# A change to a kernel

A Trainium2 kernel in raw Bass. Each change is traced through the code before it is run; then its result is given, and at the end why.

## The inputs

From the reference program:

~~~python
kernel_name = 'mk_gps_d1_gnn_r8_47cd07'
~~~

The reference program's inputs, by name, type and shape:

~~~text
x: float32 [6250, 256]
src: int32 [106250]
dst: int32 [106250]
edge_attr_256: float32 [106250, 256]
L0_gnn_weights: float32 [512, 256]
L0_gnn_h_bias: float32 [256]
L0_mix_w_qkv: float32 [256, 768]
L0_mix_b_qkv: float32 [768]
L0_mix_kln_g: float32 [32]
L0_mix_kln_b: float32 [32]
L0_mix_vln_g: float32 [32]
L0_mix_vln_b: float32 [32]
L0_mix_w1: float32 [256, 256]
L0_mix_b1: float32 [256]
L0_mix_w2: float32 [256, 256]
L0_mix_b2: float32 [256]
L0_ffn_Wr: float32 [256, 8]
L0_ffn_br: float32 [8]
L0_ffn_W1: float32 [8, 256, 512]
L0_ffn_b1: float32 [8, 512]
L0_ffn_W2: float32 [8, 512, 256]
L0_ffn_b2: float32 [8, 256]
L0_ffn_gamma: float32 [256]
L0_ffn_beta: float32 [256]
~~~

## The kernel

This version passes the check below. Parts that the changes do not touch are left out, as marked.

~~~python
from contextlib import ExitStack
import concourse.bass as bass
from concourse import mybir
ALU = mybir.AluOpType
ACT = mybir.ActivationFunctionType
AX = mybir.AxisListType.X
F32 = mybir.dt.float32
F32R = mybir.dt.float32r
I32 = mybir.dt.int32
U32 = mybir.dt.uint32
ds = bass.ds
P = 128
N = 6250
D = 256
E = 106250
KC = D // P
TN = 125
NT = N // TN
CN = 2 * TN
NC = NT // 2
CW = 256
W = 32
ST = P // W
TS = 3
SE = P * TS
GT = ST * TS
GE = P * GT
FS = E // SE
FULL = FS * SE
FRESH = E - FULL
NS = FS + 1
NG = -(-NS // ST)
NQ = NG * TS
COLS = NS * TS
assert (NG - 1) * ST + 1 == NS
RS = 6
RC = 4
RN = RC * CN
PLANES = 2 * KC + 1
PASSES = NT
HEADS = 8
HC = D // HEADS
GR = 2 * HEADS
EX = 8
F = 512
FC = 2 * F // P
EPS = 1e-5
CAPACITY = float(-(-N * 5 // (4 * EX)))
# ... lines 49 to 54 stand in the diff
KV0 = 2
FOLD = KV0 + 2 * NT + 4
DONE = [min(NG, -(-(((c + 1) * CN * E) // (N * SE) + 4) // ST)) for c in range(NC)]
FIRST = -(-(FOLD + 10) // TS)
FIN = []
LAST = NC - 1
for c in range(LAST):
    FIN.append(max(DONE[c] + 2, FIN[-1] + 1 if c else 0, FIRST + 1 - (-6 * c // 5)))
MIX = []
for c in range(NC):
    MIX.append(max(TS * FIRST - 3 + TS * 6 * c // 5, TS * (FIN[c - XC] + 5) if c >= XC else 0))
STEPS = FIN[-1] + 4
assert MIX[0] >= FOLD + 7 and all(m <= TS * g - 3 for m, g in zip(MIX, FIN + [NG])) and len(set(MIX)) == NC
REFILLS = NC - RC + 1
EMPTIED = [min(sum(d + 1 <= g for d in DONE), REFILLS) for g in range(NG)]
assert len(set(DONE)) == NC and all(EMPTIED[g] >= min(sum(d <= g for d in DONE[:-1]) - 1, REFILLS) for g in range(NG))
assert DONE[LAST] == NG and DONE[LAST - 1] == NG - 2 and FIN[-1] == NG and FIN[-2] == NG - 3 and MIX[LAST] + 3 < TS * (NG - 1)
MASKED = 1.0e6
def wait_past(eng, semaphore, value):
    if not (isinstance(value, int) and value <= 0):
        eng.wait_ge(semaphore, value)
def gps_layer(nc, x, src_l, dst_l, edges, wgnn, hbias, wkv_l, wq_t, bkv_l, bq_l, kln_g, kln_b, vln_g, vln_b,
              w1, b1_l, w2, b2, wr, br, fw1, fb1_l, fw2, fb2, gamma, beta, out):
    ctx = ExitStack()
    with ctx:
        def alloc(stack):
            return lambda name, shape, dt=F32: stack.enter_context(nc.sbuf_tensor(name, shape, dt))
        def sem(name):
            return ctx.enter_context(nc.semaphore(name))
        table = nc.dram_tensor("xn_table", [N, D], F32, kind="Internal").ap()
        base_d = nc.dram_tensor("base_rows", [N, D], F32, kind="Internal").ap()
        xt_d = nc.dram_tensor("xt_cols", [NC, P, KC * CN], F32, kind="Internal").ap()
        sb = alloc(ctx)
        ident = sb("ident", [P, P])
        ones = sb("ones", [P, P])
        r2 = sb("r2", [TN, NT])
        nmr2 = sb("nmr2", [TN, NT])
        x2 = sb("x2", [TN, NT, D])
        half = sb("half", [TN, BLK])
        ok_i = sb("ok_i", [1, 1], I32)
        wr_sb = sb("wr_sb", [P, KC, EX])
        mean_c = sb("mean_c", [P, KC])
        mean_p = sb("mean_p", [P, KC, LAST])
        xle = sb("xle", [TN, 2, D])
        xte = sb("xte", [P, 2, KC, CN])
        rt = sb("rt", [1, 16, EX])
        rs = sb("rs", [1, 16])
        top_i = sb("top_i", [1, EX], U32)
        sums = ExitStack()
        sbs = alloc(sums)
        acc = sbs("acc", [P, PLANES, RN + W])
        edge_phase = ExitStack()
        sbe = alloc(edge_phase)
        ring = sbe("ring", [P, RS, ST, 2 * D])
        s32 = sbe("s32", [P, 3, GT, W])
        pair = sbe("pair", [P, ST, W])
        counts = sbe("counts", [P, 2, P], F32R)
        ones_r = sbe("ones_r", [P, P], F32R)
        iota = sbe("iota", [P, P])
        rel = sbe("rel", [P, COLS])
        src_sb = sbe("src_sb", [P, COLS], I32)
        idx = sbe("idx", [P, GT], I32)
        bwide = sbe("bwide", [P, NS])
        brow = sbe("brow", [1, NS], I32)
        okc = sbe("okc", [P, 8])
        nrm = sbe("nrm", [TN, 2])
        nrmc = sbe("nrmc", [P, 1])
        st6n = sbe("st6n", [TN, 2, 6])
        mvn = sbe("mvn", [TN, 2, 2])
        ven = sbe("ven", [TN, 2])
        sdn = sbe("sdn", [TN, 2])
        fl = sbe("fl", [P, 2 * D])
        fl_t = sbe("fl_t", [P, 4, P])
        wg = sbe("wg", [P, 4, D])
        lns = sbe("lns", [P, 4, HC])
        lncol = sbe("lncol", [P, 1])
        bq = sbe("bq", [P, KC])
        b1c = sbe("b1c", [P, KC])
        bm = sbe("bm", [P, KC])
        brows = sbe("brows", [TN, D])
# ... lines 135 to 143 left out
        st6g = sbe("st6g", [P, RAW * ST, 6])
        mvg = sbe("mvg", [P, RAW * ST, 2])
        veg = sbe("veg", [P, RAW * ST])
        sdg = sbe("sdg", [P, RAW * ST])
        rg = sbe("rg", [P, RAW * ST])
        nmrg = sbe("nmrg", [P, RAW * ST])
# ... lines 150 to 189 left out
        xl = sbx("xl", [TN, 2, 2, D])
        xf_hi = sbx("xf_hi", [P, KC, CW], F32R)
        xf_lo = sbx("xf_lo", [P, KC, CW], F32R)
        h32 = sbx("h32", [P, FC, CW])
        h_hi = sbx("h_hi", [P, 2, FC, CW], F32R)
        h_lo = sbx("h_lo", [P, 2, FC, CW], F32R)
        xlb = sbx("xlb", [TN, 2, 2, D])
        xb = sbx("xb", [TN, 2, 2, D])
        o_sb = sbx("o_sb", [TN, 2, 2, D])
        res = sbx("res", [TN, 2, 2, D])
        st6x = sbx("st6x", [TN, 2, 6])
        mvx = sbx("mvx", [TN, 2, 2])
        vex = sbx("vex", [TN, 2, 2])
        nmx = sbx("nmx", [TN, 2, 2])
        rx = sbx("rx", [TN, 2, 2])
        bnx = sbx("bnx", [TN, 2, 2])
        bank = [ctx.enter_context(nc.psum_tensor(f"bank{b}", [P, 512], F32)) for b in range(2)]
        ps_t = ctx.enter_context(nc.psum_tensor("ps_t", [P, 1024], F32))
        bank += [ps_t[:, 0:512], ps_t[:, 512:1024]]
        bank += [ctx.enter_context(nc.psum_tensor(f"bank{b}", [P, 512], F32)) for b in range(4, 8)]
        ps_seg = [bank[0], bank[1]]
        ps_y, ps_f, ps_xt, ps_kv, ps_acc = bank[3:8]
        DEG = P
        sum_row = kvn[0:1, :, :].rearrange("p a (b d) -> p (a b) d", d=D)
        x_all = x2
        floor = fl[0:1, 0:NS]
        laps = kvn[:, :, :].rearrange("p a d -> p (a d)")[0:1, 0:2 * NS].rearrange("p (a s) -> p a s", a=2)
        planes = ps_t[:, 0:PLANES * P].rearrange("p (c n) -> p c n", c=PLANES)
        ring_flat = ring[:, :, :, :].rearrange("p r s d -> p (r s d)")
        dst_i = wg[:, :, :].rearrange("p c n -> p (c n)")[:, 0:COLS].bitcast(I32)
        rel_tmp = wstage[:, :, :].rearrange("p c n -> p (c n)")[:, 0:COLS]
        rel_s = rel[:, :].rearrange("p (s k) -> p s k", k=TS)
        ge32 = ring_flat[:, 0:GT * D].rearrange("p (k d) -> p k d", d=D)
        gx32 = ring_flat[:, GT * D:2 * GT * D].rearrange("p (k d) -> p k d", d=D)
        ghot = ring_flat[:, 2 * GT * D:2 * GT * D + GT * P].rearrange("p (k n) -> p k n", n=P)
        def wide(ap, n, m):
            return ap.unsqueeze(2).broadcast_to([ap.shape[0], n, m])
        s_dst, s_src, s_wkv, s_par = (sem(f"s_{n}") for n in ("dst", "src", "wkv", "par"))
        s_w2, s_rw, s_fb = s_wkv, s_src, s_par
        W2, ROUTER, FFN_ROWS = 16 * 2 + 16, 16 + 32, 16 * 11 + 16 * 6
        s_load = [sem(f"s_load{b}") for b in range(NB)]
        s_x = s_load
        s_st, s_mv, s_vx0, s_sx0, s_rc0, s_r1, s_xn, s_xnp, s_tab, s_zero = (sem(f"s_{n}") for n in (
            "st", "mv", "vx0", "sx0", "rc0", "r1", "xn", "xnp", "tab", "zero"))
        s_gst, s_gmv, s_gve, s_gsd, s_grc, s_gr, s_raw = (sem(f"s_{n}") for n in ("gst", "gmv", "gve", "gsd", "grc", "gr", "raw"))
        s_id, s_const, s_iota, s_mask, s_d, s_dp, s_rel, s_wprep, s_ok, s_lap = (sem(f"s_{n}") for n in (
            "id", "const", "iota", "mask", "d", "dp", "rel", "wprep", "ok", "lap"))
        s_tile, s_part, s_mean, s_lne, s_ltr, s_lxe = s_gve, s_gsd, s_grc, s_gr, s_iota, s_lap
        TILE, PART, MEAN, LNE, LTR, LXE = 2, 2, 2, 2, 2, N // RN + 1
        s_lte, LTE = s_tab, 32 * NB
        s_e, s_gat = ([sem(f"s_{n}{u}") for u in range(RS)] for n in ("e", "gat"))
        s_hot, s_pr, s_cnt, s_seg, s_fl, s_tp, s_acc = (sem(f"s_{n}") for n in ("hot", "pr", "cnt", "seg", "fl", "tp", "acc"))
        s_xm = [sem(f"s_xm{u}") for u in range(XN)]
        s_row = [sem(f"s_row{u}") for u in range(XC)]
        s_xt, s_xev, s_kvp, s_xc, s_sq, s_ve, s_sd, s_kd, s_kvn, s_ks, s_kva = (
            sem(f"s_{n}") for n in ("xt", "xev", "kvp", "xc", "sq", "ve", "sd", "kd", "kvn", "ks", "kva"))
        s_c, s_cp, s_cs = (sem(f"s_{n}") for n in ("c", "cp", "cs"))
        s_hp, s_hg, s_mp, s_b1, s_bs = (sem(f"s_{n}") for n in ("hp", "hg", "mp", "b1", "bs"))
        s_sums, s_br = (sem(f"s_{n}") for n in ("sums", "br"))
        s_ge, s_gi, s_gg, s_gv, s_gp, s_pa, s_pp, s_pv, s_carry = (sem(f"s_{n}") for n in (
            "ge", "gi", "gg", "gv", "gp", "pa", "pp", "pv", "carry"))
        s_prj, s_park, s_emp, s_spill, s_deg, s_pn, s_ps, s_sqd, s_nrm, s_x2, s_fs, s_fv, s_sdn, s_nrm2, s_r2, s_ne, s_tr, s_xe = (sem(f"s_{n}") for n in (
            "prj", "park", "emp", "spill", "deg", "pn", "ps", "sqd", "nrm", "x2", "fs", "fv", "sdn", "nrm2", "r2", "ne", "tr", "xe"))
        s_te = [sem(f"s_te{u}") for u in range(2)]
        s_rd, s_rp, s_ra, s_rm, s_top = (sem(f"s_{n}") for n in ("rd", "rp", "ra", "rm", "top"))
        s_fw1, s_fw2 = s_load[0:2], s_load[2:4]
        FW = 32 + 16
        s_b2w, s_w1h, s_w1l, s_w2s, s_w2h, s_w2l, s_bp = (sem(f"s_{n}") for n in (
            "b2w", "w1h", "w1l", "w2s", "w2h", "w2l", "bp"))
        s_xl2, s_xlb, s_xb, s_g2, s_od, s_rn, s_res, s_out = ([sem(f"s_{n}{u}") for u in range(2)] for n in (
            "xl2", "xlb", "xb", "g2", "od", "rn", "res", "out"))
        s_tl = [sem(f"s_tl{u}") for u in range(2)]
        s_xfh, s_xfl, s_g1, s_gel, s_hh, s_hl, s_xs, s_vx, s_rx, s_bnx, s_rg = (sem(f"s_{n}") for n in (
            "xfh", "xfl", "g1", "gel", "hh", "hl", "xs", "vx", "rx", "bnx", "rg"))
        block = ctx.enter_context(nc.Block())
        TABLE_DONE = 32 * NB
        def strips(t):
            return range(ST) if t < NG - 1 else range(1)
        def column(t, j, i):
            return (t * ST + j) * TS + i
# ... lines 270 to 275 stand in the diff
            return ST * t
        def kv_at(q, lag):
            n, r = divmod(q - KV0 - lag, 2)
            return n if r == 0 and 0 <= n < NT else None
        def mix_at(q, lag):
            return MIX.index(q - lag) if q - lag in MIX else None
        def fin_at(t, lag):
            return FIN.index(t - lag) if t - lag in FIN else None
        def done_at(t, lag):
            return DONE.index(t - lag) if t - lag in DONE else None
        def ring_columns(c):
            return (c % RC) * CN
        def xslot(n):
            return n % NC % XC
        def mix_rows(c):
            return 16 * (c // XN + 1)
        def x_in(c):
            return 32 * (c // XC) + 16
        def base_out(c):
            return 32 * (c // XC) + 32
        def stored(n):
            c = n % NC
            return 32 * (c // XC + 1) if n < NC else 32 * len(range(xslot(c), NC, XC)) + 16 * (c // XC + 1)
        def mixes_turned(q):
            return sum(m <= q for m in MIX)
        def turns_before(q):
            return sum(TS * (g + 2) + 2 < q for g in FIN)
        PER_PASS = (NG - 1) * GT + TS
        GE_PASS = 16 * (NG - 1) + 32
        def verdict(eng):
            eng.wait_ge(s_rel, 1)
            return eng.value_load(ok_i[0:1, 0:1], min_val=0, max_val=1)
        def general(eng, ok, group, start=None, end=None, before=None, after=None):
            with eng.If(ok < 1):
                if before is not None:
                    before()
                with eng.Fori(0, PASSES) as k:
                    if start is not None:
                        start(k)
                    with eng.Fori(0, NG - 1) as g:
                        group(k * NG + g, k, g, GT)
                    group(k * NG + (NG - 1), k, NG - 1, TS)
                    if end is not None:
                        end(k)
                if after is not None:
                    for n in range(NC, 2 * NC):
                        after(n)
        def chunks(eng, step):
            for c in range(2):
                step(c, c, 0)
            with eng.Fori(1, NC // 2 - 1) as i:
                for u in range(2):
                    step(i * 2 + u, u, i)
            for c in range(NC - 3, NC):
                step(c, c % 2, c // 2)
        @block.sync
        def _(sp):
            by_node = lambda a: a.rearrange("(p t) d -> p t d", t=NT)
            sp.dma_start(src_sb[:, :], src_l).then_inc(s_src, 16)
            sp.dma_start(dst_i, dst_l).then_inc(s_dst, 16)
            for b in range(NB):
                for a, z in ((0, 112), (112, TN)):
                    sp.dma_start(x_all[a:z, b * BLK:(b + 1) * BLK, :], by_node(x)[a:z, b * BLK:(b + 1) * BLK, :]).then_inc(s_x[b], 16)
            for b in range(NB):
                sp.wait_ge(s_xn, (BLK - BLK_DVE) * (b + 1))
                sp.wait_ge(s_xnp, BLK_DVE * (b + 1))
                for a, z in ((0, 112), (112, TN)):
                    sp.dma_start(by_node(table)[a:z, b * BLK:(b + 1) * BLK, :], x_all[a:z, b * BLK:(b + 1) * BLK, :]).then_inc(s_tab, 16)
            def edge_load(q):
                t, i = divmod(q, TS)
                u = q % RS
                wait_past(sp, s_seg, q - RS + 1)
                if t < NG - 1:
                    rows = edges[t * GE:(t + 1) * GE, :].rearrange("(j p k) d -> p j k d", p=P, k=TS)[:, :, i, :]
                    sp.dma_start(ring[:, u, :, D:2 * D], rows).then_inc(s_e[u], 16)
                else:
                    rows = edges[FULL + i:E:TS, :]
                    sp.dma_start(ring[0:rows.shape[0], u, 0, D:2 * D], rows).then_inc(s_e[u], 16)
            def mix_load(c):
                pair = lambda a: a[c * CN:(c + 1) * CN, :].rearrange("(t p) d -> p t d", p=TN)
# ... lines 356 to 388 left out
            def group(it, k, g, width):
# ... lines 390 to 393 left out
                else:
                    whole = FRESH // TS
                    sp.dma_start(ge32[0:whole, 0:TS, :].rearrange("p i d -> p (i d)"),
                                 edges[FULL:FULL + whole * TS, :].rearrange("(p i) d -> p (i d)", i=TS)).then_inc(s_ge, 16)
                    sp.dma_start(ge32[whole:whole + 1, 0:FRESH - whole * TS, :], edges[FULL + whole * TS:E, :].unsqueeze(0)).then_inc(s_ge, 16)
# ... lines 399 to 402 left out
                sp.dma_start(xch[:, xslot(n), :, :], base_d[c * CN:(c + 1) * CN, :].rearrange("(t p) d -> p t d", p=TN)).then_inc(s_row[xslot(n)], 16)
                if n == 2 * NC - 1:
                    for c in range(NC):
                        sp.wait_ge(s_row[xslot(c)], stored(NC + c))
                    for u in range(2):
                        sp.wait_ge(s_te[u], 16 * len(range(u, 2 * LAST, 2)))
            general(sp, ok, group, after=again)
            sp.wait_ge(s_sums, 1)
            def fetch_turned(c):
                if c < LAST:
                    sp.wait_ge(s_te[c % 2], 16 * (c // 2 + 1))
                else:
                    sp.wait_ge(s_lte, LTE + 16)
                wait_past(sp, s_xfl, c - 1)
                sp.dma_start(xtl[:, c % 2, :, :], xt_d[c, :, :].rearrange("p (o n) -> p o n", o=KC)).then_inc(s_tl[c % 2], 16)
            fetch_turned(0)
            for c in range(NC - XC, NC):
                sp.wait_ge(s_row[xslot(c)], stored(c))
            for u in range(2):
                sp.wait_ge(s_te[u], 16 * len(range(u, LAST, 2)))
            fetch_turned(1)
            sp.wait_ge(s_top, 1)
            chosen = [sp.value_load(top_i[0:1, j:j + 1], min_val=0, max_val=EX - 1) for j in range(2)]
            for j, e in enumerate(chosen):
                sp.dma_start(fw1_st[:, j, :, :], fw1[ds(e, 1), :, :].rearrange("e (c p) f -> p (e c) f", p=P)).then_inc(s_fw1[j], 16)
            for j, e in enumerate(chosen):
                sp.dma_start(fb1c[:, j * (FC // 2):(j + 1) * (FC // 2)],
                             fb1_l[ds(e, 1), :, :].rearrange("e p f -> p (e f)")).then_inc(s_fb, 16)
                sp.dma_start(fb2r[0:1, j, :], fb2[ds(e, 1), :]).then_inc(s_fb, 16)
            for j, e in enumerate(chosen):
                sp.dma_start(fw2_st[:, j, :, :], fw2[ds(e, 1), :, :].rearrange("e (f p) d -> p (e f) d", p=P)).then_inc(s_fw2[j], 16)
            sp.dma_start(grow[:, :], gamma.partition_broadcast(TN)).then_inc(s_fb, 16)
            sp.dma_start(berow[:, :], beta.partition_broadcast(TN)).then_inc(s_fb, 16)
            def store(c):
                rows = out[c * CN:(c + 1) * CN, :].rearrange("(t p) d -> p t d", p=TN)
                sp.wait_ge(s_res[c % 2], c // 2 + 1)
                sp.dma_start(rows, res[:, c % 2, :, :]).then_inc(s_out[c % 2], 16)
            fetch_turned(2)
            for c in range(NC):
                if c + 3 < NC:
                    fetch_turned(c + 3)
                store(c)
            sp.wait_ge(s_out[0], 16 * (NC - NC // 2))
            sp.wait_ge(s_out[1], 16 * (NC // 2))
        @block.gpsimd
        def _(pool):
            pool.memset(ident[:, :], 0.0).then_inc(s_id, 1)
            pool.memset(zcol0[:, :], 0.0).then_inc(s_const, 1)
            pool.memset(ones[:, :], 1.0).then_inc(s_const, 1)
            pool.wait_ge(s_id, 1)
            pool.affine_select(out=ident[:, :], in_=ident[:, :], compare_op=ALU.not_equal, fill=1.0, base=0,
                               pattern=[[-1, P]], channel_multiplier=1).then_inc(s_id, 1)
            pool.memset(ones_r[:, :].bitcast(F32), 1.0).then_inc(s_const, 1)
            pool.memset(half[:, :], -0.5).then_inc(s_const, 1)
            pool.memset(tab_in[:, :], 1.0).then_inc(s_const, 1)
            pool.iota(iota_i[:, :], [[1, P]], base=0, channel_multiplier=0).then_inc(s_iota, 1)
            pool.memset(block_mask[:, :], 0.0).then_inc(s_mask, 1)
            pool.wait_ge(s_mask, 1)
            for j in range(P // HC):
                pool.memset(block_mask[j * HC:(j + 1) * HC, j * HC:(j + 1) * HC], 1.0 / N).then_inc(s_mask, 1)
            pool.wait_ge(s_mask, 1 + P // HC)
            pool.memset(xt[:, :, :, :], 0.0).then_inc(s_const, 1)
            edges_of = [0] + [min(ST * d, NS) for d in DONE[:-1]] + [NS]
            for c in range(NC):
                pool.memset(floor[0:1, edges_of[c]:edges_of[c + 1]], float(CN * c)).then_inc(s_const, 1)
            def gather(to, index, done, rows=table):
                pool.indirect_dma_start(
                    out=to, out_offset=None, in_=rows,
                    in_offset=bass.IndirectOffsetOnAxis(ap=index, axis=0),
                ).then_inc(done, 16)
            pool.wait_ge(s_src, 16)
            for q in range(RAW):
                t, i = divmod(q, TS)
                for j in range(ST):
                    c = column(t, j, i)
                    gather(ring[:, q, j, 0:D], src_sb[:, c:c + 1], s_gat[q], x)
            ok = verdict(pool)
            pool.wait_ge(s_tab, TABLE_DONE)
            for q in range(RAW, NQ):
                t, i = divmod(q, TS)
# ... lines 483 to 488 stand in the diff
                pool.sem_inc(s_carry, 1)
                pool.tensor_copy(idx[:, 0:width], src_sb[:, ds(g * GT, width)]).then_inc(s_gi, 1)
                pool.wait_ge(s_gi, it + 1)
                pool.sem_inc(s_carry, 1)
                for c in range(width):
                    gather(gx32[:, c, :], idx[:, c:c + 1], s_gg)
            def end(k):
                pool.wait_ge(s_gp, (k + 1) * NG + 1)
                pool.sem_inc(s_carry, 1)
                pool.inc_swdge_sem([s_gg], [16 * PER_PASS], mode="sub")
            general(pool, ok, group, end=end)
            pool.wait_ge(s_sums, 1)
            pool.wait_ge(s_top, 1)
            pool.wait_ge(s_b2w, 1)
            pool.wait_ge(s_fb, FFN_ROWS)
            def residual(c, u, i):
                pool.wait_ge(s_xl2[u], i * 2 + 2)
                wait_past(pool, s_od[u], i)
                pool.tensor_tensor(xlb[:, u, :, :], xl[:, u, :, :], b2w[:, :].unsqueeze(1).broadcast_to([TN, 2, D]),
                                   ALU.add).then_inc(s_xlb[u], 1)
            def step(c, u, i):
                if not (isinstance(c, int) and c + 1 >= NC):
                    residual(c + 1, 1 - u, i + u)
                wait_past(pool, s_res[u], i)
                pool.tensor_tensor(xb[:, u, :, :], x2[:, ds(c * 2, 2), :], berow[:, :].unsqueeze(1).broadcast_to([TN, 2, D]),
                                   ALU.add).then_inc(s_xb[u], 1)
                pool.wait_ge(s_vx, c * 2 + 2)
                wait_past(pool, s_bnx, c)
                pool.tensor_tensor(rx[:, u, :], vex[:, u, :], half[:, 0:2], ALU.pow).then_inc(s_rx, 1)
                pool.wait_ge(s_rx, c + 1)
                pool.tensor_tensor(bnx[:, u, :], nmx[:, u, :], rx[:, u, :], ALU.mult).then_inc(s_bnx, 1)
            residual(0, 0, 0)
            chunks(pool, step)
        @block.scalar
        def _(act):
            def copy(o, i):
                return nc.scalar.activation(o, i, ACT.Copy)
            def empty(a, z):
                return copy(acc[:, :, a:z], zcol0[:, :].unsqueeze(2).broadcast_to([P, PLANES, z - a]))
            act.wait_ge(s_const, 1)
            empty(0, RN + W).then_inc(s_zero, 1)
            act.wait_ge(s_const, 6 + NC)
            nc.scalar.activation(tab_in[:, 1:2], tab_in[:, 0:1], ACT.Sqrt)
            def block_roots(b):
                act.wait_ge(s_vx0, b + 1)
                nc.scalar.activation(sdx[:, b % 2, :], ve[:, b % 2, :], ACT.Sqrt).then_inc(s_sx0, 1)
            block_roots(0)
            for b in range(NB):
                act.wait_ge(s_r1, b + 1)
                for j in range(BLK - BLK_DVE):
                    t = b * BLK + j
                    if j == BLK - BLK_DVE - 1 and b + 1 < NB:
                        block_roots(b + 1)
                    nc.scalar.activation(x_all[:, t, :], x_all[:, t, :], ACT.Identity, bias=nmr1[:, t:t + 1],
                                         scale=r1[:, t:t + 1]).then_inc(s_xn, 1)
            for h in range(2):
                tiles = slice(h * RAW * ST // 2, (h + 1) * RAW * ST // 2)
                act.wait_ge(s_gve, h + 1)
                nc.scalar.activation(sdg[:, tiles], veg[:, tiles], ACT.Sqrt).then_inc(s_gsd, 1)
                act.wait_ge(s_gr, h + 1)
                for k in range(tiles.start, tiles.stop):
                    q, j = divmod(k, ST)
                    nc.scalar.activation(ring[:, q, j, 0:D], ring[:, q, j, 0:D], ACT.Identity, bias=nmrg[:, k:k + 1],
                                         scale=rg[:, k:k + 1]).then_inc(s_raw, 1)
            ok = verdict(act)
            def evict(t):
                act.wait_ge(s_seg, TS * (t + 1))
                wait_past(act, s_tp, t)
                copy(fl[:, :], ps_seg[t % 2][:, :]).then_inc(s_fl, 1)
            def degree_roots(c):
                act.wait_ge(s_nrm, 2 * c + 1)
                nc.scalar.activation(nrm[:, :], nrm[:, :], ACT.Sqrt).then_inc(s_sqd, 1)
            def park(c):
                act.wait_ge(s_prj, c + 1)
                act.wait_ge(s_nrm, 2 * c + 2)
                act.wait_ge(s_xt, 2 * c + 2)
                if c == 0:
                    act.wait_ge(s_tab, TABLE_DONE)
                for j in range(2):
                    parked = nc.scalar.activation(x2[:, 2 * c + j, :], ps_f[0:TN, j * D:(j + 1) * D], ACT.Copy, scale=nrm[:, j:j + 1])
# ... lines 569 to 630 left out
            for q in range(TS * STEPS):
                t, i = divmod(q, TS)
                if i == 0 and 1 <= t <= NG:
                    evict(t - 1)
                if i == 0 and t == NG:
# ... lines 636 to 638 left out
                if i == 2 and done_at(t, 1) is not None and t < NG - 1:
# ... lines 640 to 664 left out
            def flush(k):
                act.wait_ge(s_gp, k * NG + (NG + 1))
# ... lines 667 to 745 left out
        def _(pe):
# ... lines 747 to 755 left out
            def strip_sums(q):
                t, i = divmod(q, TS)
                u = q % RS
# ... lines 759 to 762 left out
                if q < RAW:
                    pe.wait_ge(s_raw, ST * (q + 1))
                else:
                    pe.wait_ge(s_gat[u], arrived(q))
                for j in strips(t):
# ... lines 768 to 770 left out
            def transposes(t, projected):
                n = W * len(strips(t))
# ... lines 773 to 899 left out
            for q in range(TS * (NG - 1)):
                t, i = divmod(q, TS)
# ... lines 902 to 922 left out
            for q in range(TS * (NG - 1), NQ):
                strip_sums(q)
            transposes(NG - 2, LAST - 1)
# ... lines 926 to 928 left out
            transposes(NG - 1, LAST)
# ... lines 930 to 1015 left out
        def _(v):
# ... lines 1017 to 1037 left out
            def raw_stats(h):
                tiles = slice(h * RAW * ST // 2, (h + 1) * RAW * ST // 2)
                for k in range(tiles.start, tiles.stop):
                    q, j = divmod(k, ST)
                    if j == 0:
                        v.wait_ge(s_gat[q], arrived(q))
# ... lines 1044 to 1049 left out
            def raw_scales(h):
                tiles = slice(h * RAW * ST // 2, (h + 1) * RAW * ST // 2)
# ... lines 1052 to 1114 left out
            def one_hot(t):
                m = TS * len(strips(t))
# ... lines 1117 to 1121 left out
            def strip_counts(t):
                m = len(strips(t))
# ... lines 1124 to 1147 left out
            def sums(t):
                bases = [v.value_load(brow[0:1, t * ST + j:t * ST + j + 1], min_val=0, max_val=RN) for j in strips(t)]
# ... lines 1150 to 1270 left out
            for q in range(TS * STEPS):
                t, i = divmod(q, TS)
                if i == 0 and t + 1 < NG:
                    one_hot(t + 1)
                if i == 2 and t + 1 < NG:
# ... lines 1276 to 1290 left out
                if i == 2 and 1 <= t <= NG:
# ... lines 1292 to 1303 left out
            def start(k):
                v.wait_ge(s_gp, k * NG + 1)
# ... lines 1306 to 1312 left out
            def end(k):
                v.wait_ge(s_gp, k * NG + (NG + 1))
# ... lines 1315 to 1323 left out
            def before():
# ... lines 1325 to 1331 left out
            general(v, ok, group, start, end, before, again)
# ... lines 1333 to 1480 left out
~~~

## The check

Each version is built for the chip and then run in the instruction-level simulator with its race detector on. The run must end, and the outputs must be finite and agree with the reference within bounds. A version can fail by a data race, a semaphore race, a deadlock, NaN or inf, wrong values, a read of memory that it has not written, or a refusal by the build. The simulator fills memory that was never written with NaN and refuses most reads of bytes that still belong to an earlier tile. The race detector takes semaphore waits and drains, with what follows from them, as order. Queue order serves between TensorE's matmuls and transposes, except in the row-tile case below; on another engine it does not order a compute instruction's write after an earlier compute instruction's read, whatever the distance. It also counts as data races, when nothing orders them, two engines on one PSUM bank and 32-partition quadrant, reads included; two matmuls from different row tiles of one tiling mode into one bank and quadrant; and two Pool instructions in which different Q7 cores both read or both write the same 16 partitions, the cores being counted from each operand's start partition. A wait on an engine's compute instruction covers its earlier compute instructions. Most reads of SBUF or PSUM bytes last written under another tensor's name are refused, padding included.

## Change 1, to the kernel above

~~~diff
--- before.py
+++ after.py
@@ -49,6 +49,7 @@
 BLK = 10
 BLK_DVE = 2
 RAW = RS
+AHEAD = 3
 NB = NT // BLK
 XN = 2
 XC = 6
@@ -270,6 +271,10 @@
         def arrived(q):
             u = q % RS
             return 16 * sum(len(strips(p // TS)) for p in range(u, q + 1, RS))
+        def landed(g):
+            whole = ST * TS * (NG - 1)
+            q, j = divmod(g, ST) if g < whole else (TS * (NG - 1) + g - whole, 0)
+            return q % RS, arrived(q) - 16 * (len(strips(q // TS)) - 1 - j)
         def loaded(q):
             return 16 * (q // RS + 1)
         def strips_before(t):
@@ -483,6 +488,9 @@
                 wait_past(pool, s_seg, q - RS + 1)
                 for j in strips(t):
                     c = column(t, j, i)
+                    before = ST * q + j - AHEAD if t < NG - 1 else ST * TS * (NG - 1) + i - AHEAD
+                    u, count = landed(before)
+                    pool.wait_ge(s_gat[u], count)
                     gather(ring[:, q % RS, j, 0:D], src_sb[:, c:c + 1], s_gat[q % RS])
             def group(it, k, g, width):
                 pool.wait_ge(s_gp, it + 1)
~~~

### Trace

1. The diff in order.
   - Hunk 1 adds `AHEAD = 3`.
   - Hunk 2 adds `landed(g)`, which maps gather number g to a semaphore index `q % RS` and a count.
   - Hunk 3 adds, before each gather with q >= RAW, `pool.wait_ge(s_gat[u], count)` on the gather three earlier. It touches the six semaphores `s_gat`, the Pool queue and the names `before`, `u`, `count`. No buffer, PSUM bank or shape changes.

2. Constants. ST = 4 and TS = 3, so SE = 384 and FS = 106250 // 384 = 276. FULL = 105984, FRESH = 266, NS = 277, NG = 70, NQ = 210 and RS = RAW = 6. Slots q = 0..206 have four gathers each and q = 207..209 have one. `whole` = 4*3*69 = 828.

3. Is the numbering right at the start? For q=6, j=0, `before` = 24+0-3 = 21, and `divmod(21, 4)` = (5, 1). u = 5, `arrived(5)` = 64, and the count is 64 - 16*(4-1-1) = 32. That is the value if the first two gathers of slot 5 finish in order, so the arithmetic matches the intent.

4. A middle trip, q=100, with u = 4 for q itself.
   - j=0: before = 397, giving slot 99, j=1, `arrived(99)` - 32.
   - j=1: before = 398, giving slot 99, j=2, `arrived(99)` - 16.
   - j=2: before = 399, giving slot 99, j=3, the full count.
   - j=3: before = 400, giving slot 100, j=0, `arrived(100)` - 48.

5. The tail, t=69. For i=0,1,2, before = 825, 826, 827, which is slot 206 with j = 1, 2, 3. u = 2, and `arrived(206)` = 16*4*35 = 2240. The counts are 2208, 2224 and 2240. The branch `g < whole` is always taken, so the numbering never indexes outside the range.

6. Can a new wait hang? Each one names a gather already issued by Pool, and the requested count never exceeds the increments issued on that semaphore. Those DMAs complete without needing Pool again. The preceding `wait_past(pool, s_seg, q - RS + 1)` is unchanged, and of Pool's gather counts PE needs `arrived(q - 6)` for it, all issued earlier. No cycle forms.

7. Do names clash? `before` is a local of the Pool function, whereas `general` has its own parameter. `residual` and `step` take `u` as a parameter. `count` is a Python integer, so the wait takes a plain constant and stands legally on the Pool queue.

8. Who can meet the wait of step 3? At q=6, j=0, Pool has issued all four gathers of slot 5 with `.then_inc(done, 16)` on the one semaphore `s_gat[5]`. Nothing on Pool has waited for gathers 22 and 23. The wait `s_gat[5] >= 32` therefore has 64 increments outstanding or landed that may feed it. The `s_seg` wait is for PE's sums of slot 0, and what lies behind it is partly left out. The verdict wait `s_rel` and the table wait `s_tab` speak of other work; whatever lies behind `s_rel` is partly left out.

9. Does the queue order those increments? The Trainium skill's DMA page says the semaphore counts sixteen engines that finish independently, and that with two DMAs in flight on one semaphore an earlier one's threshold can be filled by the later one's early completions. It gives Pool's path no exemption. Gathers 20..23 can thus reach 32 in several mixes, and 32 does not identify gather 21.

10. Could a first-trip accident hide it, with slot 5 already full through `raw_stats`? That would apply only to q=6. At q=6, j=3, before = 24 is slot 6, j=0, with `s_gat[0] >= 80`. Gathers j=1 and j=2 of slot 6 were issued on `s_gat[0]` just before, with no wait covering j=2 (gather 26). The same form recurs for every full q at j=3, and at j=0 and j=1 for the preceding slot.

11. Did the old code take such partial counts? `pe.wait_ge(s_gat[u], arrived(q))` asks for all increments issued so far on that semaphore. The next gathers on u are held by `s_seg` until PE has passed the slot, so the total is unambiguous. `v.wait_ge(s_gat[q], arrived(q))` in `raw_stats` has the same form. The partial thresholds are new.

12. Does data suffer? The consumers still wait for the full count, and the ring slot reuse wait stands. The partial waits only throttle Pool, so values should remain right and no data race appears.

13. Weighing. Numbering, hang, legality and data close. What remains is a wait below the issued total on a semaphore with several unordered DMA completions, certain at q=6, j=3 and repeated throughout. The forecast is a semaphore race report, with the small doubt that the detector might treat same-queue Pool completions as ordered.

Verdict before the run: it fails with a semaphore race (chance of passing: 14 in 100).

### Result

The version failed with a semaphore race.

~~~text
SemaphoreRace: Pool (I-1133) waits for semaphore $142 s_gat0 >= 80, which can be met by Pool (I-1122) (incremented it to 80) and also by Pool (I-1130) (incremented it to 112): on hardware the wait may pass after either.
~~~

## Trying a fix

Step 10 found it: at q=6, j=3, `s_gat0 >= 80` means gather 24 (I-1122, to 80), but gather 26 (I-1130, to 112) is already issued. Each throttle wait must ask for its semaphore's whole issued total, at partial places and tail alike.

~~~diff
--- before.py
+++ after.py
@@ -489,7 +489,8 @@
                 for j in strips(t):
                     c = column(t, j, i)
-                    before = ST * q + j - AHEAD if t < NG - 1 else ST * TS * (NG - 1) + i - AHEAD
-                    u, count = landed(before)
-                    pool.wait_ge(s_gat[u], count)
+                    if j % AHEAD == 0:
+                        before = ST * q + j - 1 if t < NG - 1 else ST * TS * (NG - 1) + i - 1
+                        u, count = landed(before)
+                        pool.wait_ge(s_gat[u], count)
                     gather(ring[:, q % RS, j, 0:D], src_sb[:, c:c + 1], s_gat[q % RS])
             def group(it, k, g, width):
~~~

Waits now stand at j=0, for the full `arrived(q - 1)`, and at j=3, for `arrived(q) - 16`, the three gathers issued on that semaphore. Every later increment is issued behind the wait, so none can stand in. At most three of these gathers stay in flight, and the tail waits for counts of slots 206, 207 and 208 in full. No wait needs an unissued gather. The small remaining risk is a left-out use of `s_gat`. Chance of passing: 92 in 100.

The patched version passed the check.

The run confirms that waits for the whole issued total are unambiguous; the patched version was not run on a chip. The patch cures the fault and keeps the bound of three, but adds more order than needed: the wait at j=0 could stand at j=2, and the three tail gathers now go one at a time. That gives up the overlap across slots of a window reaching three gathers back. No run tested the tail alone.

## Why change 1 failed

The message states the rule, and the Trainium skill's DMA page agrees: two DMAs in flight on one semaphore can fill each other's threshold. Before the change, Pool had no such throttle and the printed consumers waited for full counts.

On a chip the early pass would be real, but here it would only loosen a throttle. By the printed code no data would be harmed (not run).

The trace in hindsight. Step 10 decided it, with steps 9 and 11 supplying the rule and the contrast with full counts. Steps 8 and 9 apply that rule to slot 5, which rests on left-out lines: whether `s_seg`, `s_rel` or their predecessors already cover that slot is not printed. The message names `s_gat0`, not the earlier `s_gat[5] >= 32`, so slot 5 was likely covered. Step 10 raised exactly that doubt and moved to the wait that such cover cannot reach. Step 6 is wrong in one detail: for q = 6 to 11 the slot q - 6 is below `RAW`, so PE waits for `s_raw`, which follows a scaling done for three slots at a time, and not for `arrived(q - 6)` alone. Its conclusion stands, since Pool issued all those gathers before q = 6. The result settles step 13's doubt: the detector does not take Pool-queue gather completions as ordered. The patched version passed with the throttle kept and each wait raised to everything issued on its semaphore.

To carry over. When a throttle is added on a DMA semaphore, compare each wait's threshold with everything issued on that semaphore by then. If a later DMA on it may already be in flight before the counted ones have landed, a partial count does not identify which one landed, even when they come from one queue. A later DMA that is ordered after the wait, or after the counted ones have landed, is safe.
